# Cross-attention over text and box-masked image-prompt keys, with output projection

A Trainium2 kernel in raw Bass, and a series of changes to it. Each change is traced through the code, then its result is given.

A setup block transposes the context, streams 42 weight chunks through a ring of four slots, splits each into a hi and a lo part, forms keys, values and the box mask, and stores keys and values to scratch in DRAM. The main block then runs 16 groups of 512 queries, two per batch, with B = 8, KD = 5, KC = 8, KEYS = 64 and GT = 4. In each group `tensor` does transposes, and does scores and products as three hi/lo matmuls, `scalar` writes copies, hi parts and exponentials, and `vector` does lo parts, maxima, sums and outputs. `gpsimd` adds the mask, subtracts maxima, normalises, adds the bias to the residual and rebuilds `k_hi`, `k_lo`, `v_hi` and `v_lo` per batch, while `sync` loads and stores. Semaphores that count completions over the whole run order the engines, with thresholds computed from the group g and the batch b.

## The inputs

The reference program's inputs, by name, type and shape:

~~~text
x: float32 [8, 1024, 640]
ctx_2048: float32 [8, 64, 1024]
fside_Bx4x4_0: float32 [8, 4, 4]
L0_xattn_w_q: float32 [640, 640]
L0_xattn_w_k: float32 [1024, 640]
L0_xattn_w_v: float32 [1024, 640]
L0_xattn_w_k_ip: float32 [1024, 640]
L0_xattn_w_v_ip: float32 [1024, 640]
L0_xattn_w_out: float32 [640, 640]
L0_xattn_b_out: float32 [640]
~~~

## The kernel

This version passes the check below.

~~~python
from contextlib import ExitStack
import concourse.bass as bass
from concourse import mybir
F32 = mybir.dt.float32
F32R = mybir.dt.float32r
ACT = mybir.ActivationFunctionType
ALU = mybir.AluOpType
AX = mybir.AxisListType
P = 128
HEADS, DH = 20, 32
NIP = 8
BOXES = 4
NEG = -10000.0
GRID = 32
GQ = 512
GT = GQ // P
RING = 4
def attention_kernel(nc, x, ctx, bbox, w_q, w_k, w_v, w_k_ip, w_v_ip, w_out, b_out, grid_x, grid_y, out):
    B, S, D = x.shape
    KEYS, C = ctx.shape[1:]
    NTEXT = KEYS - NIP
    KD, KC = D // P, C // P
    NG = B * S // GQ
    GPB = S // GQ
    TPB = S // P
    HPT = P // DH
    PAIRS = HEADS // 2
    CW = HPT * KEYS
    SW = HEADS * KEYS
    UNITS = GT * SW // 512
    HALF = D // 2
    PB = 2 * NTEXT
    NPB = B // 2
    TT, TI = B * NTEXT, B * NIP
    SCALE = float(DH) ** -0.5
    x_g = x.rearrange("b (h t p) d -> (b h) p t d", t=GT, p=P)
    out_t = out.rearrange("b (h t p) d -> (b h) t p d", t=GT, p=P)
    k_scratch = nc.dram_tensor("k_scratch", (P, B, KD * KEYS), F32).ap()
    v_scratch = nc.dram_tensor("v_scratch", (B, KEYS, D), F32).ap()
    whole = ExitStack()
    with whole:
        def sb(name, shape, dt=F32, stack=whole):
            return stack.enter_context(nc.sbuf_tensor(name, shape, dt))
        def sem(name):
            return whole.enter_context(nc.semaphore(name))
        bank = [whole.enter_context(nc.psum_tensor(f"bank{i}", [P, 512], F32)) for i in range(8)]
        ident = sb("ident", [P, P])
        wq_hi, wq_lo = sb("wq_hi", [P, KD, D], F32R), sb("wq_lo", [P, KD, D], F32R)
        wo_hi, wo_lo = sb("wo_hi", [P, KD, D], F32R), sb("wo_lo", [P, KD, D], F32R)
        xin = sb("xin", [P, 2, GT, D])
        mask = sb("mask", [P, B * TPB, NIP])
        bias = sb("bias", [P, D])
        x_loaded = [sem("x_loaded0"), sem("x_loaded1")]
        small_loaded = sem("small_loaded")
        ident_zeroed, ident_made = sem("ident_zeroed"), sem("ident_made")
        setup = ExitStack()
        with setup:
            ctx_text = sb("ctx_text", [PB, NPB, C], F32, setup)
            ctx_ip = sb("ctx_ip", [TI, C], F32, setup)
            ctxT_hi = sb("ctxT_hi", [P, KC, TT + TI], F32R, setup)
            ctxT_lo = sb("ctxT_lo", [P, KC, TT + TI], F32R, setup)
            w_raw = sb("w_raw", [P, RING, D], F32, setup)
            w_hi = sb("w_hi", [P, RING, D], F32R, setup)
            w_lo = sb("w_lo", [P, RING, D], F32R, setup)
            k_all = sb("k_all", [P, B, KD, KEYS], F32, setup)
            k_ip = sb("k_ip", [P, D], F32, setup)
            v_text = sb("v_text", [PB, NPB, D], F32, setup)
            v_ip = sb("v_ip", [P, D], F32, setup)
            boxes = sb("boxes", [P, B * BOXES, 4], F32, setup)
            gx, gy = sb("gx", [P, 1], F32, setup), sb("gy", [P, TPB], F32, setup)
            in_x = sb("inside_x", [P, 2, B * BOXES], F32, setup)
            in_y = sb("inside_y", [P, 2, B * BOXES, TPB], F32, setup)
            inside = sb("inside", [P, B, BOXES, TPB], F32, setup)
            any_in = sb("any_in", [P, B, TPB], F32, setup)
            chunks = [(w, k) for w in (w_v, w_k, w_k_ip, w_v_ip) for k in range(KC)]
            KV_CHUNKS = len(chunks)
            chunks += [(w, k) for w in (w_q, w_out) for k in range(KD)]
            V0, K0, KI0, VI0 = (i * KC for i in range(4))
            WQ0, WO0 = KV_CHUNKS, KV_CHUNKS + KD
            def split_dst(c):
                if c < WQ0:
                    return w_hi[:, c % RING, :], w_lo[:, c % RING, :]
                if c < WO0:
                    return wq_hi[:, c - WQ0, :], wq_lo[:, c - WQ0, :]
                return wo_hi[:, c - WO0, :], wo_lo[:, c - WO0, :]
            ctx_loaded = sem("ctx_loaded")
            w_loaded = [sem(f"w_loaded{i}") for i in range(RING)]
            w_hi_done, w_lo_done, w_used = sem("w_hi_done"), sem("w_lo_done"), sem("w_used")
            ctxT_ready, ctxT_hi_done, ctxT_lo_done = sem("ctxT_ready"), sem("ctxT_hi_done"), sem("ctxT_lo_done")
            v_text_ready, k_text_ready = sem("v_text_ready"), sem("k_text_ready")
            k_ip_ready, v_ip_ready, k_ipT_ready = sem("k_ip_ready"), sem("v_ip_ready"), sem("k_ipT_ready")
            v_text_act, v_text_dve = sem("v_text_act"), sem("v_text_dve")
            k_text_act, k_text_dve = sem("k_text_act"), sem("k_text_dve")
            k_ip_act, k_ip_dve = sem("k_ip_act"), sem("k_ip_dve")
            v_ip_act, v_ip_dve, k_ipT_act = sem("v_ip_act"), sem("v_ip_dve"), sem("k_ipT_act")
            mask_step, scratch_stored = sem("mask_step"), sem("scratch_stored")
            with nc.Block() as block:
                @block.sync
                def _(sp):
                    pairs = ctx.rearrange("(i j) k c -> j k i c", j=2)
                    for j in range(2):
                        sp.dma_start(ctx_text[j * NTEXT:(j + 1) * NTEXT, :, :], pairs[j, 0:NTEXT, :, :]).then_inc(ctx_loaded, 16)
                    for b in range(B):
                        sp.dma_start(ctx_ip[b * NIP:(b + 1) * NIP, :], ctx[b, NTEXT:KEYS, :]).then_inc(ctx_loaded, 16)
                    for c, (w, k) in enumerate(chunks):
                        if c >= RING:
                            sp.wait_ge(w_lo_done, c - RING + 1)
                        sp.dma_start(w_raw[:, c % RING, :], w[k * P:(k + 1) * P, :]).then_inc(w_loaded[c % RING], 16)
                    v_pairs = v_scratch.rearrange("(i j) k d -> j k i d", j=2)
                    sp.wait_ge(v_text_act, NPB)
                    sp.wait_ge(v_text_dve, NPB)
                    for j in range(2):
                        sp.dma_start(v_pairs[j, 0:NTEXT, :, :], v_text[j * NTEXT:(j + 1) * NTEXT, :, :]).then_inc(scratch_stored, 16)
                    sp.wait_ge(v_ip_act, 1)
                    sp.wait_ge(v_ip_dve, 1)
                    for b in range(B):
                        sp.dma_start(v_scratch[b, NTEXT:KEYS, :], v_ip[P - TI + b * NIP:P - TI + (b + 1) * NIP, :]).then_inc(scratch_stored, 16)
                    sp.wait_ge(k_text_act, (KD + 1) // 2)
                    sp.wait_ge(k_text_dve, KD // 2)
                    sp.wait_ge(k_ipT_act, 2)
                    sp.dma_start(k_scratch.rearrange("p b n -> p (b n)"), k_all[:].rearrange("p b m k -> p (b m k)")).then_inc(scratch_stored, 16)
                    sp.wait_ge(scratch_stored, 16 * (3 + B))
                @block.gpsimd
                def _(pool):
                    nc.gpsimd.memset(ident[:], 0.0).then_inc(ident_zeroed, 1)
                    pool.wait_ge(ident_zeroed, 1)
                    nc.gpsimd.affine_select(out=ident[:], in_=ident[:], compare_op=ALU.not_equal, fill=1.0, base=0,
                                            pattern=[[-1, P]], channel_multiplier=1).then_inc(ident_made, 1)
                    for c in range(len(chunks)):
                        hi, lo = split_dst(c)
                        pool.wait_ge(w_hi_done, c + 1)
                        nc.gpsimd.tensor_tensor(lo, w_raw[:, c % RING, :], hi.bitcast(F32), ALU.subtract).then_inc(w_lo_done, 1)
                @block.scalar
                def _(act):
                    for u in range(2):
                        act.dma_start(xin[:, u, :, :], x_g[u]).then_inc(x_loaded[u], 16)
                    act.dma_start(bias[:], b_out.rearrange("(o d) -> o d", o=1).broadcast_to([P, D])).then_inc(small_loaded, 16)
                    act.dma_start(boxes[:].rearrange("p n f -> p (n f)"),
                                  bbox.rearrange("(o b) m f -> o (b m f)", o=1).broadcast_to([P, B * BOXES * 4])).then_inc(small_loaded, 16)
                    act.dma_start(gx[:], grid_x).then_inc(small_loaded, 16)
                    act.dma_start(gy[:], grid_y).then_inc(small_loaded, 16)
                    def round_chunk(c):
                        act.wait_ge(w_loaded[c % RING], 16 * (c // RING + 1))
                        if RING <= c < WQ0:
                            w, k = divmod(c - RING, KC)
                            if k == KC - 1:
                                act.wait_ge(*((v_text_ready, 2 * NPB), (k_text_ready, KD), (k_ip_ready, 2))[w])
                            else:
                                act.wait_ge(w_used, w * (KC - 1) + k + 1)
                        nc.scalar.activation(split_dst(c)[0], w_raw[:, c % RING, :], ACT.Copy).then_inc(w_hi_done, 1)
                    for k in range(KC):
                        act.wait_ge(ctxT_ready, k + 1)
                        nc.scalar.activation(ctxT_hi[:, k, :], bank[k][:], ACT.Copy).then_inc(ctxT_hi_done, 1)
                    for c in range(V0, K0 + RING):
                        round_chunk(c)
                    for i in range(NPB):
                        act.wait_ge(v_text_ready, 2 * i + 1)
                        nc.scalar.activation(v_text[:, i, 0:HALF], bank[2 * i][0:PB, 0:HALF], ACT.Copy).then_inc(v_text_act, 1)
                    for c in range(K0 + RING, KI0 + RING):
                        round_chunk(c)
                    for m in range(0, KD, 2):
                        act.wait_ge(k_text_ready, m + 1)
                        nc.scalar.activation(k_all[:, :, m, 0:NTEXT], bank[m][:, 0:TT].rearrange("p (b k) -> p b k", b=B),
                                             ACT.Copy, scale=SCALE).then_inc(k_text_act, 1)
                    for c in range(KI0 + RING, VI0 + RING):
                        round_chunk(c)
                    act.wait_ge(k_ip_ready, 1)
                    nc.scalar.activation(k_ip[:, 0:HALF], bank[5][:, 0:HALF], ACT.Copy).then_inc(k_ip_act, 1)
                    for c in range(VI0 + RING, len(chunks)):
                        round_chunk(c)
                    act.wait_ge(v_ip_ready, 1)
                    nc.scalar.activation(v_ip[:, 0:HALF], bank[7][:, 0:HALF], ACT.Copy).then_inc(v_ip_act, 1)
                    for n, (m0, m1) in enumerate(((0, KD - 1), (KD - 1, KD))):
                        act.wait_ge(k_ipT_ready, n + 1)
                        nc.scalar.activation(
                            k_all[:, :, m0:m1, NTEXT:KEYS].rearrange("p b m k -> p m b k"),
                            bank[1 + n][:, 0:(m1 - m0) * P].rearrange("p (m n) -> p m n", n=P)[:, :, P - TI:P].rearrange("p m (b k) -> p m b k", b=B),
                            ACT.Copy, scale=SCALE).then_inc(k_ipT_act, 1)
                @block.vector
                def _(dve):
                    for k in range(KC):
                        dve.wait_ge(ctxT_hi_done, k + 1)
                        nc.vector.tensor_tensor(ctxT_lo[:, k, :], bank[k][:], ctxT_hi[:, k, :].bitcast(F32), ALU.subtract).then_inc(ctxT_lo_done, 1)
                    steps = [0]
                    def step(ins):
                        ins.then_inc(mask_step, 1)
                        steps[0] += 1
                        dve.wait_ge(mask_step, steps[0])
                    def edge(f, cols=None):
                        e = boxes[:, :, f]
                        return e if cols is None else e.unsqueeze(2).broadcast_to([P, B * BOXES, cols])
                    dve.wait_ge(small_loaded, 64)
                    y_all = gy[:].unsqueeze(1).broadcast_to([P, B * BOXES, TPB])
                    nc.vector.tensor_scalar(in_x[:, 0, :], edge(0), gx[:, 0:1], None, ALU.is_le)
                    nc.vector.tensor_scalar(in_x[:, 1, :], edge(2), gx[:, 0:1], None, ALU.is_ge)
                    nc.vector.tensor_tensor(in_y[:, 0, :, :], y_all, edge(1, TPB), ALU.is_ge)
                    step(nc.vector.tensor_tensor(in_y[:, 1, :, :], y_all, edge(3, TPB), ALU.is_le))
                    step(nc.vector.tensor_tensor(in_x[:, 0, :], in_x[:, 0, :], in_x[:, 1, :], ALU.mult))
                    step(nc.vector.tensor_tensor(in_y[:, 0, :, :], in_y[:, 0, :, :], in_y[:, 1, :, :], ALU.mult))
                    ins_all = inside[:].rearrange("p b m t -> p (b m) t")
                    step(nc.vector.tensor_tensor(ins_all, in_y[:, 0, :, :], in_x[:, 0, :].unsqueeze(2).broadcast_to([P, B * BOXES, TPB]), ALU.mult))
                    step(nc.vector.tensor_reduce(any_in[:], inside[:].rearrange("p b m t -> p b t m"), AX.X, ALU.max))
                    mask_b = mask[:].rearrange("p (b t) k -> p b t k", b=B)
                    for n in range(BOXES):
                        nc.vector.tensor_scalar(mask_b[:, :, :, n], any_in[:], NEG, None, ALU.mult)
                        last = nc.vector.tensor_scalar(mask_b[:, :, :, BOXES + n], inside[:, :, n, :], 1.0, -NEG, ALU.subtract, ALU.mult)
                    step(last)
                    for i in range(NPB):
                        dve.wait_ge(v_text_ready, 2 * i + 2)
                        nc.vector.tensor_copy(v_text[:, i, HALF:D], bank[2 * i + 1][0:PB, 0:HALF]).then_inc(v_text_dve, 1)
                    for m in range(1, KD, 2):
                        dve.wait_ge(k_text_ready, m + 1)
                        nc.vector.tensor_scalar(k_all[:, :, m, 0:NTEXT], bank[m][:, 0:TT].rearrange("p (b k) -> p b k", b=B),
                                                SCALE, None, ALU.mult).then_inc(k_text_dve, 1)
                    dve.wait_ge(k_ip_ready, 2)
                    nc.vector.tensor_copy(k_ip[:, HALF:D], bank[6][:, 0:HALF]).then_inc(k_ip_dve, 1)
                    dve.wait_ge(v_ip_ready, 2)
                    nc.vector.tensor_copy(v_ip[:, HALF:D], bank[0][:, 0:HALF]).then_inc(v_ip_dve, 1)
                @block.tensor
                def _(pe):
                    pe.wait_ge(ident_made, 1)
                    pe.wait_ge(ctx_loaded, 16 * (2 + B))
                    for k in range(KC):
                        cols = slice(k * P, (k + 1) * P)
                        for i in range(NPB):
                            nc.tensor.transpose(bank[k][:, i * PB:(i + 1) * PB], ctx_text[:, i, cols], ident[0:PB, 0:PB])
                        nc.tensor.transpose(bank[k][:, TT:TT + TI], ctx_ip[:, cols], ident[0:TI, 0:TI]).then_inc(ctxT_ready, 1)
                    def three(dst, a_hi, a_lo, b_hi, b_lo, first, last):
                        nc.tensor.matmul(dst, a_hi, b_hi, start=first, stop=False)
                        nc.tensor.matmul(dst, a_hi, b_lo, start=False, stop=False)
                        return nc.tensor.matmul(dst, a_lo, b_hi, start=False, stop=last)
                    def tokens_times_w(c, toks, h, dst, first, last):
                        k, s, cols = c % KC, c % RING, slice(h * HALF, (h + 1) * HALF)
                        return three(dst, ctxT_hi[:, k, toks], ctxT_lo[:, k, toks], w_hi[:, s, cols], w_lo[:, s, cols], first, last)
                    pe.wait_ge(ctxT_lo_done, KC)
                    for k in range(KC):
                        pe.wait_ge(w_lo_done, V0 + k + 1)
                        for n in range(2 * NPB):
                            i, h = n // 2, n % 2
                            ins = tokens_times_w(V0 + k, slice(i * PB, (i + 1) * PB), h, bank[n][0:PB, 0:HALF], k == 0, k == KC - 1)
                            if k == KC - 1:
                                ins.then_inc(v_text_ready, 1)
                        if k < KC - 1:
                            ins.then_inc(w_used, 1)
                    for k in range(KC):
                        pe.wait_ge(w_lo_done, K0 + k + 1)
                        s = (K0 + k) % RING
                        for m in range(KD):
                            if k == 0:
                                pe.wait_ge(v_text_dve if m % 2 else v_text_act, m // 2 + 1)
                            rows = slice(m * P, (m + 1) * P)
                            ins = three(bank[m][:, 0:TT], w_hi[:, s, rows], w_lo[:, s, rows], ctxT_hi[:, k, 0:TT], ctxT_lo[:, k, 0:TT],
                                        k == 0, k == KC - 1)
                            if k == KC - 1:
                                ins.then_inc(k_text_ready, 1)
                        if k < KC - 1:
                            ins.then_inc(w_used, 1)
                    ip_toks = slice(TT + TI - P, TT + TI)
                    for k in range(KC):
                        pe.wait_ge(w_lo_done, KI0 + k + 1)
                        for h in range(2):
                            if k == 0:
                                pe.wait_ge(v_text_act if h else v_text_dve, NPB if h else NPB - 1)
                            ins = tokens_times_w(KI0 + k, ip_toks, h, bank[5 + h][:, 0:HALF], k == 0, k == KC - 1)
                            if k == KC - 1:
                                ins.then_inc(k_ip_ready, 1)
                        if k < KC - 1:
                            ins.then_inc(w_used, 1)
                    for k in range(KC):
                        pe.wait_ge(w_lo_done, VI0 + k + 1)
                        for h in range(2):
                            if k == 0:
                                pe.wait_ge(k_text_act if h else v_text_dve, 1 if h else NPB)
                            ins = tokens_times_w(VI0 + k, ip_toks, h, bank[0 if h else 7][:, 0:HALF], k == 0, k == KC - 1)
                            if k == KC - 1:
                                ins.then_inc(v_ip_ready, 1)
                        if k < KC - 1:
                            ins.then_inc(w_used, 1)
                    pe.wait_ge(k_ip_act, 1)
                    pe.wait_ge(k_ip_dve, 1)
                    pe.wait_ge(k_text_dve, 1)
                    pe.wait_ge(k_text_act, 2)
                    for m in range(KD):
                        ins = nc.tensor.transpose(bank[1 + m // (KD - 1)][:, m % (KD - 1) * P:(m % (KD - 1) + 1) * P], k_ip[:, m * P:(m + 1) * P], ident[:])
                        if m >= KD - 2:
                            ins.then_inc(k_ipT_ready, 1)
        res = sb("res", [P, 2, GT, D])
        xT_hi, xT_lo = sb("xT_hi", [P, KD, GQ], F32R), sb("xT_lo", [P, KD, GQ], F32R)
        pT_hi, pT_lo, PT_RING = xT_hi, xT_lo, KD
        qT_hi, qT_lo = sb("qT_hi", [P, KD, GQ], F32R), sb("qT_lo", [P, KD, GQ], F32R)
        prob = sb("prob", [P, GT * SW])
        oT_hi, oT_lo = sb("oT_hi", [P, KD, GQ], F32R), sb("oT_lo", [P, KD, GQ], F32R)
        zero = sb("zero", [P, 1])
        k_raw, v_raw = sb("k_raw", [P, KD, KEYS]), sb("v_raw", [P, D])
        k_hi, k_lo = sb("k_hi", [P, KD, HPT, KEYS], F32R), sb("k_lo", [P, KD, HPT, KEYS], F32R)
        v_hi, v_lo = sb("v_hi", [P, PAIRS * P], F32R), sb("v_lo", [P, PAIRS * P], F32R)
        top, total, inv = sb("top", [P, GT, 2, HEADS]), sb("total", [P, GT, 2, HEADS]), sb("inv", [P, GT, 2, HEADS])
        s_bank, t_bank, p_bank, o_bank = bank[0:2], bank[2:4], bank[4:6], bank[6:8]
        k_raw_loaded, v_raw_loaded = sem("k_raw_loaded"), sem("v_raw_loaded")
        kv_zeroed, k_built, v_built, k_hi_built, v_hi_built = (sem(n) for n in ("kv_zeroed", "k_built", "v_built", "k_hi_built", "v_hi_built"))
        score_ready, xT_ready, q_ready, pT_ready, pv_ready, out_ready = (
            sem(n) for n in ("score_ready", "xT_ready", "q_ready", "pT_ready", "pv_ready", "out_ready"))
        score_copied, xT_hi_done, q_hi_done, pT_hi_done, pv_hi_done, exp_done = (
            sem(n) for n in ("score_copied", "xT_hi_done", "q_hi_done", "pT_hi_done", "pv_hi_done", "exp_done"))
        xT_lo_done, q_lo_done, pT_lo_done, pv_lo_done, max_done, sum_done, inv_done, out_done = (
            sem(n) for n in ("xT_lo_done", "q_lo_done", "pT_lo_done", "pv_lo_done", "max_done", "sum_done", "inv_done", "out_done"))
        mask_added, max_subbed, prob_done, res_done = (sem(n) for n in ("mask_added", "max_subbed", "prob_done", "res_done"))
        stored = [sem("stored0"), sem("stored1")]
        def wait(eng, s, value):
            if not (isinstance(value, int) and value <= 0):
                eng.wait_ge(s, value)
        def units_for_tile(t):
            return -(-(t + 1) * SW // 512)
        def tile(t):
            return prob[:, t * SW:(t + 1) * SW].rearrange("p (h k) -> p h k", k=KEYS)
        SPANS = ((0, NTEXT), (NTEXT, KEYS))
        with nc.Block() as block:
            @block.sync
            def _(sp):
                def load_k(b):
                    wait(sp, k_built, HPT * b)
                    sp.dma_start(k_raw[:].rearrange("p m k -> p (m k)"), k_scratch[:, b, :]).then_inc(k_raw_loaded, 16)
                def load_v(b):
                    wait(sp, v_built, 4 * b)
                    for h in range(2):
                        sp.dma_start(v_raw[h * KEYS:(h + 1) * KEYS, :], v_scratch[b]).then_inc(v_raw_loaded, 16)
                def load_x(g, u):
                    sp.wait_ge(xT_ready, KD * (g + 1))
                    sp.wait_ge(res_done, g + 1)
                    sp.dma_start(xin[:, u, :, :], x_g[g + 2]).then_inc(x_loaded[u], 16)
                def store(g, u, t):
                    sp.wait_ge(out_done, 2 * GT * g + 2 * (t + 1))
                    sp.dma_start(out_t[g, t], res[:, u, t, :]).then_inc(stored[u], 16)
                def group(g, u, b, stores, loads_x, loads_kv):
                    if loads_kv and u == 0:
                        load_k(b + 1)
                    if loads_kv and u == 1:
                        load_v(b + 1)
                    if stores:
                        store(g - 1, 1 - u, 0)
                        store(g - 1, 1 - u, 1)
                    if loads_x:
                        load_x(g, u)
                    if stores:
                        store(g - 1, 1 - u, 2)
                        store(g - 1, 1 - u, 3)
                load_k(0)
                load_v(0)
                group(0, 0, 0, False, True, True)
                group(1, 1, 0, True, True, True)
                with sp.Fori(1, B - 1) as b:
                    group(2 * b, 0, b, True, True, True)
                    group(2 * b + 1, 1, b, True, True, True)
                group(NG - 2, 0, B - 1, True, False, False)
                group(NG - 1, 1, B - 1, True, False, False)
                for t in range(GT):
                    store(NG - 1, 1, t)
                for u in range(2):
                    sp.wait_ge(stored[u], 16 * GT * NG // 2)
            @block.gpsimd
            def _(pool):
                def build_k(b):
                    pool.wait_ge(k_raw_loaded, 16 * (b + 1))
                    wait(pool, score_ready, UNITS * GPB * b)
                    for j in range(HPT):
                        rows = slice(j * DH, (j + 1) * DH)
                        nc.gpsimd.tensor_tensor(k_hi[rows, :, j, :], k_raw[rows, :, :], zero[rows, :].unsqueeze(2).broadcast_to([DH, KD, KEYS]), ALU.add).then_inc(k_hi_built, 1)
                    pool.wait_ge(k_hi_built, HPT * (b + 1))
                    for j in range(HPT):
                        rows = slice(j * DH, (j + 1) * DH)
                        nc.gpsimd.tensor_tensor(k_lo[rows, :, j, :], k_raw[rows, :, :], k_hi[rows, :, j, :].bitcast(F32), ALU.subtract).then_inc(k_built, 1)
                    pool.wait_ge(k_built, HPT * (b + 1))
                def v_cols(v, j):
                    half = v[j * KEYS:(j + 1) * KEYS, :].rearrange("p (m c) -> p m c", c=2 * P)
                    return [half[:, :, i * (P + P // 2) + j * DH:i * (P + P // 2) + (j + 1) * DH] for i in range(2)]
                def v_src(j):
                    half = v_raw[j * KEYS:(j + 1) * KEYS, :].rearrange("p (m c) -> p m c", c=P)
                    return [half[:, :, i * P // 2 + j * DH:i * P // 2 + (j + 1) * DH] for i in range(2)]
                def build_v(b, g):
                    pool.wait_ge(v_raw_loaded, 32 * (b + 1))
                    wait(pool, pv_ready, KD * g)
                    for j in range(2):
                        for dst, src in zip(v_cols(v_hi, j), v_src(j)):
                            nc.gpsimd.tensor_tensor(dst, src, zero[j * KEYS:(j + 1) * KEYS, :].unsqueeze(2).broadcast_to([KEYS, KD, DH]), ALU.add).then_inc(v_hi_built, 1)
                    pool.wait_ge(v_hi_built, 4 * (b + 1))
                    for j in range(2):
                        for dst, src, hi in zip(v_cols(v_lo, j), v_src(j), v_cols(v_hi, j)):
                            nc.gpsimd.tensor_tensor(dst, src, hi.bitcast(F32), ALU.subtract).then_inc(v_built, 1)
                    pool.wait_ge(v_built, 4 * (b + 1))
                def add_mask(g, t):
                    pool.wait_ge(score_copied, UNITS * g + units_for_tile(t))
                    ip = tile(t)[:, :, NTEXT:KEYS]
                    m = mask[:, GT * g + t, :].unsqueeze(1).broadcast_to([P, HEADS, NIP])
                    nc.gpsimd.tensor_tensor(ip, ip, m, ALU.add).then_inc(mask_added, 1)
                def sub_max(g, t):
                    pool.wait_ge(max_done, GT * g + t + 1)
                    for n, (k0, k1) in enumerate(SPANS):
                        s = tile(t)[:, :, k0:k1]
                        m = top[:, t, n, :].unsqueeze(2).broadcast_to([P, HEADS, k1 - k0])
                        ins = nc.gpsimd.tensor_tensor(s, s, m, ALU.subtract)
                    ins.then_inc(max_subbed, 1)
                def normalise(g, t):
                    pool.wait_ge(inv_done, GT * g + t + 1)
                    for n, (k0, k1) in enumerate(SPANS):
                        s = tile(t)[:, :, k0:k1]
                        r = inv[:, t, n, :].unsqueeze(2).broadcast_to([P, HEADS, k1 - k0])
                        ins = nc.gpsimd.tensor_tensor(s, s, r, ALU.mult)
                    ins.then_inc(prob_done, 1)
                def residual(g, u, n):
                    pool.wait_ge(x_loaded[u], 16 * (n + 1))
                    wait(pool, stored[u], 16 * GT * n)
                    nc.gpsimd.tensor_tensor(res[:, u, :, :], xin[:, u, :, :], bias[:].unsqueeze(1).broadcast_to([P, GT, D]), ALU.add).then_inc(res_done, 1)
                def group(g, u, b, builds_v, builds_k):
                    add_mask(g, 0)
                    add_mask(g, 1)
                    sub_max(g, 0)
                    add_mask(g, 2)
                    sub_max(g, 1)
                    add_mask(g, 3)
                    sub_max(g, 2)
                    sub_max(g, 3)
                    if builds_v:
                        pool.wait_ge(max_subbed, GT * (g + 1))
                        build_v(b, g)
                    residual(g, u, b)
                    for t in range(GT):
                        normalise(g, t)
                    if builds_k:
                        pool.wait_ge(prob_done, GT * (g + 1))
                        build_k(b + 1)
                for buf in (k_hi[:].rearrange("p m j k -> p (m j k)"), k_lo[:].rearrange("p m j k -> p (m j k)"), v_hi[:], v_lo[:], zero[:]):
                    nc.gpsimd.memset(buf if buf.dtype == F32 else buf.bitcast(F32), 0.0).then_inc(kv_zeroed, 1)
                pool.wait_ge(kv_zeroed, 5)
                build_k(0)
                build_v(0, 0)
                group(0, 0, 0, False, False)
                group(1, 1, 0, False, True)
                with pool.Fori(1, B - 1) as b:
                    group(2 * b, 0, b, True, False)
                    group(2 * b + 1, 1, b, False, True)
                group(NG - 2, 0, B - 1, True, False)
                group(NG - 1, 1, B - 1, False, False)
            @block.scalar
            def _(act):
                def hi_part(ready, count, dst, src, done):
                    act.wait_ge(ready, count)
                    nc.scalar.activation(dst, src[:], ACT.Copy).then_inc(done, 1)
                def copy_scores(g, u):
                    act.wait_ge(score_ready, UNITS * g + u + 1)
                    nc.scalar.activation(prob[:, u * 512:(u + 1) * 512], s_bank[u % 2][:], ACT.Copy).then_inc(score_copied, 1)
                def exponentials(g, t):
                    act.wait_ge(max_subbed, GT * g + t + 1)
                    nc.scalar.activation(prob[:, t * SW:(t + 1) * SW], prob[:, t * SW:(t + 1) * SW], ACT.Exp).then_inc(exp_done, 1)
                def xT_part(g, k):
                    hi_part(xT_ready, KD * g + k + 1, xT_hi[:, k, :], t_bank[k % 2], xT_hi_done)
                def q_part(g, m):
                    hi_part(q_ready, KD * g + m + 1, qT_hi[:, m, :], p_bank[m % 2], q_hi_done)
                def pT_part(g, p):
                    hi_part(pT_ready, PAIRS * g + p + 1, pT_hi[:, p % PT_RING, :], t_bank[(p + 1) % 2], pT_hi_done)
                def pv_part(g, m):
                    hi_part(pv_ready, KD * g + m + 1, oT_hi[:, m, :], p_bank[(m + 1) % 2], pv_hi_done)
                def group(g, more):
                    for u in range(UNITS):
                        copy_scores(g, u)
                    exponentials(g, 0)
                    for k in range(KD):
                        if more:
                            xT_part(g + 1, k)
                        if k + 1 < GT:
                            exponentials(g, k + 1)
                    if more:
                        for m in range(KD):
                            q_part(g + 1, m)
                    for p in range(4):
                        pT_part(g, p)
                    for m in range(3):
                        pv_part(g, m)
                        pT_part(g, 2 * m + 4)
                        pT_part(g, 2 * m + 5)
                    pv_part(g, 3)
                    pv_part(g, 4)
                for k in range(KD):
                    xT_part(0, k)
                for m in range(KD):
                    q_part(0, m)
                group(0, True)
                group(1, True)
                with act.Fori(1, B - 1) as b:
                    group(2 * b, True)
                    group(2 * b + 1, True)
                group(NG - 2, True)
                group(NG - 1, False)
            @block.vector
            def _(dve):
                def lo_part(hi_done, count, dst, src, hi, done):
                    dve.wait_ge(hi_done, count)
                    nc.vector.tensor_tensor(dst, src[:], hi.bitcast(F32), ALU.subtract).then_inc(done, 1)
                def xT_part(g, k):
                    lo_part(xT_hi_done, KD * g + k + 1, xT_lo[:, k, :], t_bank[k % 2], xT_hi[:, k, :], xT_lo_done)
                def q_part(g, m):
                    lo_part(q_hi_done, KD * g + m + 1, qT_lo[:, m, :], p_bank[m % 2], qT_hi[:, m, :], q_lo_done)
                def pT_part(g, p):
                    s = p % PT_RING
                    lo_part(pT_hi_done, PAIRS * g + p + 1, pT_lo[:, s, :], t_bank[(p + 1) % 2], pT_hi[:, s, :], pT_lo_done)
                def pv_part(g, m):
                    lo_part(pv_hi_done, KD * g + m + 1, oT_lo[:, m, :], p_bank[(m + 1) % 2], oT_hi[:, m, :], pv_lo_done)
                def maxima(g, t):
                    dve.wait_ge(mask_added, GT * g + t + 1)
                    for n, (k0, k1) in enumerate(SPANS):
                        ins = nc.vector.tensor_reduce(top[:, t, n, :], tile(t)[:, :, k0:k1], AX.X, ALU.max)
                    ins.then_inc(max_done, 1)
                def sums(g, t):
                    dve.wait_ge(exp_done, GT * g + t + 1)
                    for n, (k0, k1) in enumerate(SPANS):
                        ins = nc.vector.tensor_reduce(total[:, t, n, :], tile(t)[:, :, k0:k1], AX.X, ALU.add)
                        ins.then_inc(sum_done, 1)
                    dve.wait_ge(sum_done, 2 * (GT * g + t + 1))
                    nc.vector.reciprocal(inv[:, t, :, :], total[:, t, :, :]).then_inc(inv_done, 1)
                def output(g, u, j):
                    t, h = j // 2, j % 2
                    r = res[:, u, t, h * HALF:(h + 1) * HALF]
                    if j == 0:
                        dve.wait_ge(res_done, g + 1)
                    dve.wait_ge(out_ready, 2 * GT * g + j + 1)
                    nc.vector.tensor_tensor(r, o_bank[h][:, 0:HALF], r, ALU.add).then_inc(out_done, 1)
                def group(g, u, before, more):
                    for t in range(GT):
                        maxima(g, t)
                    for k in range(KD):
                        if before:
                            output(g - 1, 1 - u, k)
                        if more:
                            xT_part(g + 1, k)
                        if k in (1, 2):
                            sums(g, k - 1)
                    for m in range(KD):
                        if more:
                            q_part(g + 1, m)
                        if m in (0, 1):
                            sums(g, m + 2)
                    pT_part(g, 0)
                    pT_part(g, 1)
                    if before:
                        output(g - 1, 1 - u, 5)
                    pT_part(g, 2)
                    pT_part(g, 3)
                    if before:
                        output(g - 1, 1 - u, 6)
                        output(g - 1, 1 - u, 7)
                    for m in range(3):
                        pv_part(g, m)
                        pT_part(g, 2 * m + 4)
                        pT_part(g, 2 * m + 5)
                    pv_part(g, 3)
                    pv_part(g, 4)
                for k in range(KD):
                    xT_part(0, k)
                for m in range(KD):
                    q_part(0, m)
                group(0, 0, False, True)
                group(1, 1, True, True)
                with dve.Fori(1, B - 1) as b:
                    group(2 * b, 0, True, True)
                    group(2 * b + 1, 1, True, True)
                group(NG - 2, 0, True, True)
                group(NG - 1, 1, True, False)
                for j in range(2 * GT):
                    output(NG - 1, 1, j)
            @block.tensor
            def _(pe):
                def three(dst, a_hi, a_lo, b_hi, b_lo, first, last):
                    nc.tensor.matmul(dst, a_hi, b_hi, start=first, stop=False)
                    nc.tensor.matmul(dst, a_hi, b_lo, start=False, stop=False)
                    return nc.tensor.matmul(dst, a_lo, b_hi, start=False, stop=last)
                def score_unit(g, u, b, new_batch):
                    wait(pe, score_copied, UNITS * g + u - 1)
                    if u == 0 and new_batch:
                        pe.wait_ge(k_built, HPT * (b + 1))
                    for half in range(2):
                        t, m = divmod(2 * u + half, KD)
                        if t == 0:
                            pe.wait_ge(q_lo_done, KD * g + m + 1)
                        q_cols = slice(t * P, (t + 1) * P)
                        flat = [k[:, m, :, :].rearrange("p j k -> p (j k)") for k in (k_hi, k_lo)]
                        ins = three(s_bank[u % 2][:, half * CW:(half + 1) * CW], qT_hi[:, m, q_cols], qT_lo[:, m, q_cols], *flat, True, True)
                    ins.then_inc(score_ready, 1)
                def x_transpose(g, u, n, k):
                    if k == 0:
                        pe.wait_ge(x_loaded[u], 16 * (n + 1))
                    if k < 2:
                        wait(pe, pT_lo_done, PAIRS * (g - 1))
                    else:
                        pe.wait_ge(xT_lo_done, KD * g + k - 1)
                    for t in range(GT):
                        ins = nc.tensor.transpose(t_bank[k % 2][:, t * P:(t + 1) * P], xin[:, u, t, k * P:(k + 1) * P], ident[:])
                    ins.then_inc(xT_ready, 1)
                def q_tile(g, m):
                    if m < 2:
                        wait(pe, pv_lo_done, KD * (g - 1))
                    else:
                        pe.wait_ge(q_lo_done, KD * g + m - 1)
                    cols = slice(m * P, (m + 1) * P)
                    for k in range(KD):
                        if m == 0:
                            pe.wait_ge(xT_lo_done, KD * g + k + 1)
                        ins = three(p_bank[m % 2][:], wq_hi[:, k, cols], wq_lo[:, k, cols], xT_hi[:, k, :], xT_lo[:, k, :], k == 0, k == KD - 1)
                    ins.then_inc(q_ready, 1)
                def p_transpose(g, p, more):
                    if p < 2:
                        wait(pe, xT_lo_done, KD * (g + 2) if more else KD * (g + 1))
                        if not more:
                            pe.wait_ge(pT_lo_done, PAIRS * g)
                    else:
                        pe.wait_ge(pT_lo_done, PAIRS * g + p - 1)
                    for t in range(GT):
                        if p == 0:
                            pe.wait_ge(prob_done, GT * g + t + 1)
                        src = prob[:, t * SW + p * P:t * SW + (p + 1) * P]
                        ins = nc.tensor.transpose(t_bank[(p + 1) % 2][:, t * P:(t + 1) * P], src, ident[:])
                    ins.then_inc(pT_ready, 1)
                def pv_tile(g, m, b, new_batch, more):
                    if m == 0 and new_batch:
                        pe.wait_ge(v_built, 4 * (b + 1))
                    if m < 2:
                        pe.wait_ge(q_lo_done, KD * (g + 2) if more else KD * (g + 1))
                        if not more:
                            pe.wait_ge(pv_lo_done, KD * g)
                    else:
                        pe.wait_ge(pv_lo_done, KD * g + m - 1)
                    pe.wait_ge(pT_lo_done, PAIRS * g + 2 * m + 2)
                    for i in range(2):
                        p = 2 * m + i
                        s, cols = p % PT_RING, slice(p * P, (p + 1) * P)
                        ins = three(p_bank[(m + 1) % 2][:], v_hi[:, cols], v_lo[:, cols], pT_hi[:, s, :], pT_lo[:, s, :], i == 0, i == 1)
                    ins.then_inc(pv_ready, 1)
                def out_half(g, j):
                    t, h = j // 2, j % 2
                    if j == 0:
                        pe.wait_ge(pv_lo_done, KD * (g + 1))
                    if j >= 2:
                        pe.wait_ge(out_done, 2 * GT * g + j - 1)
                    rows, cols = slice(t * P, (t + 1) * P), slice(h * HALF, (h + 1) * HALF)
                    for k in range(KD):
                        ins = three(o_bank[h][:, 0:HALF], oT_hi[:, k, rows], oT_lo[:, k, rows], wo_hi[:, k, cols], wo_lo[:, k, cols], k == 0, k == KD - 1)
                    ins.then_inc(out_ready, 1)
                def group(g, u, b, new_batch, n_next, before, more):
                    for n in range(UNITS):
                        score_unit(g, n, b, new_batch)
                    for k in range(KD):
                        if before:
                            out_half(g - 1, k)
                        if more:
                            x_transpose(g + 1, 1 - u, n_next, k)
                    if more:
                        for m in range(KD):
                            q_tile(g + 1, m)
                    p_transpose(g, 0, more)
                    p_transpose(g, 1, more)
                    if before:
                        out_half(g - 1, 5)
                    p_transpose(g, 2, more)
                    p_transpose(g, 3, more)
                    if before:
                        out_half(g - 1, 6)
                        out_half(g - 1, 7)
                    for m in range(3):
                        pv_tile(g, m, b, new_batch, more)
                        p_transpose(g, 2 * m + 4, more)
                        p_transpose(g, 2 * m + 5, more)
                    pv_tile(g, 3, b, new_batch, more)
                    pv_tile(g, 4, b, new_batch, more)
                for k in range(KD):
                    x_transpose(0, 0, 0, k)
                for m in range(KD):
                    q_tile(0, m)
                group(0, 0, 0, True, 0, False, True)
                group(1, 1, 0, False, 1, True, True)
                with pe.Fori(1, B - 1) as b:
                    group(2 * b, 0, b, True, b, True, True)
                    group(2 * b + 1, 1, b, False, b + 1, True, True)
                group(NG - 2, 0, B - 1, True, B - 1, True, True)
                group(NG - 1, 1, B - 1, False, B, True, False)
                for j in range(2 * GT):
                    out_half(NG - 1, j)
_INS = ["x", "ctx_2048", "fside_Bx4x4_0", "L0_xattn_w_q", "L0_xattn_w_k", "L0_xattn_w_v", "L0_xattn_w_k_ip",
        "L0_xattn_w_v_ip", "L0_xattn_w_out", "L0_xattn_b_out"]
def kernel(**inputs):
    import numpy as np
    import concourse.bacc as bacc
    from concourse.bass_utils import run_bass_kernel_spmd
    nc = bacc.Bacc("TRN2", target_bir_lowering=False, num_devices=1)
    arrays, args = {}, []
    for name in _INS:
        a = np.ascontiguousarray(inputs[name])
        arrays[f"in_{name}"] = a
        args.append(nc.dram_tensor(f"in_{name}", a.shape, mybir.dt.from_np(a.dtype), kind="ExternalInput").ap())
    seq = inputs["x"].shape[1]
    line = np.arange(GRID, dtype=np.float32) * np.float32(1.0 / (GRID - 1))
    n = np.arange(seq).reshape(seq // P, P).T
    for name, g in (("grid_x", line[n[:, 0:1] % GRID]), ("grid_y", line[n // GRID])):
        g = np.ascontiguousarray(g)
        arrays[name] = g
        args.append(nc.dram_tensor(name, g.shape, F32, kind="ExternalInput").ap())
    shape = tuple(inputs["x"].shape)
    args.append(nc.dram_tensor("out", shape, F32, kind="ExternalOutput").ap())
    attention_kernel(nc, *args)
    r = run_bass_kernel_spmd(nc, [arrays], core_ids=[0])
    return r.results[0]["out"]
~~~

## The check

Each version is built for the chip and then run in the instruction-level simulator with its race detector on. The run must end, and the outputs must be finite and agree with the reference within bounds. A version can fail by a data race (a PSUM bank conflict among them), a semaphore race, a deadlock, NaN or inf, wrong values, a read of memory that it has not written, or a refusal by the build. The simulator fills memory that was never written with NaN and refuses most reads of bytes that still belong to an earlier tile.

## Change 1, to the kernel above

~~~diff
--- before.py
+++ after.py
@@ -262,6 +262,8 @@
                             if k == 0:
                                 pe.wait_ge(v_text_act if h else v_text_dve, NPB if h else NPB - 1)
                             ins = tokens_times_w(KI0 + k, ip_toks, h, bank[5 + h][:, 0:HALF], k == 0, k == KC - 1)
+                            if k == 0 and h == 0:
+                                ins.then_inc(w_used, 1)
                             if k == KC - 1:
                                 ins.then_inc(k_ip_ready, 1)
                         if k < KC - 1:
@@ -272,6 +274,8 @@
                             if k == 0:
                                 pe.wait_ge(k_text_act if h else v_text_dve, 1 if h else NPB)
                             ins = tokens_times_w(VI0 + k, ip_toks, h, bank[0 if h else 7][:, 0:HALF], k == 0, k == KC - 1)
+                            if k == 0 and h == 0:
+                                ins.then_inc(w_used, 1)
                             if k == KC - 1:
                                 ins.then_inc(v_ip_ready, 1)
                         if k < KC - 1:
~~~

The change adds a `w_used` increment after the first half of the first `w_k_ip` chunk and of the first `w_v_ip` chunk. Two things are to be checked: whether the `w_used` counts awaited for `w_k_ip` slots imply that both halves have read `w_hi` and `w_lo`, and whether the same holds for any `w_v_ip` slot that `round_chunk` reuses.

`w_v` and `w_k` each raise `w_used` seven times, so the count is 14 when `w_k_ip` starts. Its first chunk, 16, sits in slot 0. The new line raises the count to 15 after h = 0, and the end of h = 1 makes it 16. `round_chunk(20)` also uses slot 0; there `divmod(16, KC)` gives w = 2 and k = 0, so `scalar` waits for 2 * 7 + 0 + 1 = 15. That is met when only columns 0 to 319 have been used. The h = 1 group still reads `w_hi[:, 0, 320:640]` in its first and third matmuls, and the activation writes the whole slot. Nothing orders that write after them. `gpsimd` follows on `w_hi_done` 21 and rewrites `w_lo`, which the second matmul of h = 1 reads.

Chunks 28 to 31 reuse the slots of `w_v_ip` chunks 24 to 27, with thresholds 22 to 25. The `w_k_ip` phase alone now ends at 14 + 1 + 7 = 22, so `round_chunk(28)` can write slot 0 before chunk 24 has been read. This second fault comes later, since `scalar` reaches chunk 20 first.

Verdict: it fails with a data race.

Result: the version failed with a data race.

~~~text
RaceCondition: Single-core race (core 0)
WRITE(w_hi) without proper synchronization with prior op READ(w_hi) which is PE instruction #358, but this WRITE is only synchronized with PE instructions through #355.
Prior Instruction I-853 :  PE Matmult out=[dt.float32@bank6_set:[[512, 128], [1, 320]]] in=[dt.float32r@w_hi_set+320:[[2560, 128], [1, 320]], dt.float32r@ctxT_lo_set+384:[[4096, 128], [1, 128]]] start_tensor_calc=False stop_tensor_calc=False tile_size=(128, 128) tile_position=(0, 0)  update:S[w_used]++1
Current Instruction I-348 : ACT Activation wait:S[w_used]>=15 out=[dt.float32r@w_hi_set:[[2560, 128], [1, 640]]] in=[dt.float32@w_raw_set:[[2560, 128], [1, 640]], 0, 1, 0] func=ActivationFunctionType.Copy  update:S[w_hi_done]++1
~~~

## Change 2, to the kernel above

~~~diff
--- before.py
+++ after.py
@@ -558,11 +558,9 @@
                 for m in range(KD):
                     q_part(0, m)
                 group(0, 0, False, True)
-                group(1, 1, True, True)
-                with dve.Fori(1, B - 1) as b:
-                    group(2 * b, 0, True, True)
-                    group(2 * b + 1, 1, True, True)
-                group(NG - 2, 0, True, True)
+                with dve.Fori(0, B - 1) as i:
+                    group(2 * i + 1, 1, True, True)
+                    group(2 * i + 2, 0, True, True)
                 group(NG - 1, 1, True, False)
                 for j in range(2 * GT):
                     output(NG - 1, 1, j)
@@ -575,7 +573,7 @@
                 def score_unit(g, u, b, new_batch):
                     wait(pe, score_copied, UNITS * g + u - 1)
                     if u == 0 and new_batch:
-                        pe.wait_ge(k_built, HPT * (b + 1))
+                        pe.wait_ge(k_built, b + 1)
                     for half in range(2):
                         t, m = divmod(2 * u + half, KD)
                         if t == 0:
~~~

The change regroups the `vector` loop into odd-even pairs of groups and lowers the `k_built` threshold in `score_unit` from `HPT * (b + 1)` to `b + 1`. Two things are to be checked: whether the new `dve.Fori` runs every group once, in order, with the right `u`, and whether all of a batch's `k_hi` and `k_lo` writes precede its first score matmul.

`dve.Fori(0, B - 1)` gives i from 0 to 6. Its body runs groups `2 * i + 1` with u = 1 and `2 * i + 2` with u = 0, that is 1 to 14, between group 0 and group 15. Each group runs once and in order, u is the parity of g, and the flags stay `True, True`. The first place holds.

`build_k(0)` writes four `k_hi` pieces, waits for `k_hi_built` 4, then writes four `k_lo` pieces of 32 rows, each raising `k_built` by one. `score_unit(0, 0, 0, True)` now waits for `k_built` 1, which one piece supplies. All of `k_hi` is in place by then. The second matmul of `three` reads `k_lo[:, 0, :, :]` on all 128 rows, though, and the pieces for j = 1 to 3, rows 32 to 127, are not covered. Its other wait, `q_lo_done`, comes from `vector` and covers no `gpsimd` write, so the read is unordered against the j = 1 write.

For batch 1 the threshold is 2, already met by the four increments of batch 0, so `build_k(1)` is not awaited either. Batch 0 comes first.

Verdict: it fails with a data race.

Result: the version failed with a data race.

~~~text
RaceCondition: Single-core race (core 0)
READ(k_lo) without proper synchronization with prior op WRITE(k_lo) which is Pool instruction #60, but this READ is only synchronized with Pool instructions through #59.
Prior Instruction I-1172 :  PL TensorTensor out=[dt.float32r@k_lo_set+41024:[[1280, 32], [256, 5], [1, 64]]] in=[dt.float32@k_raw_set+10240:[[320, 32], [1, 320]], dt.float32@k_hi_set+41024:[[1280, 32], [256, 5], [1, 64]]] op=AluOpType.subtract  update:S[k_built]++1
Current Instruction I-2830 :  PE Matmult out=[dt.float32@bank0_set:[[512, 128], [1, 256]]] in=[dt.float32r@k_lo_set:[[1280, 128], [1, 256]], dt.float32r@qT_hi_set:[[2560, 128], [1, 128]]] start_tensor_calc=False stop_tensor_calc=False tile_size=(128, 128) tile_position=(0, 0) 
~~~

## Change 3, to the kernel above

~~~diff
--- before.py
+++ after.py
@@ -347,10 +347,10 @@
                 load_k(0)
                 load_v(0)
                 group(0, 0, 0, False, True, True)
-                group(1, 1, 0, True, True, True)
-                with sp.Fori(1, B - 1) as b:
-                    group(2 * b, 0, b, True, True, True)
-                    group(2 * b + 1, 1, b, True, True, True)
+                with sp.Fori(0, B - 2) as i:
+                    group(2 * i + 1, 1, i, True, True, True)
+                    group(2 * i + 2, 0, i + 1, True, True, True)
+                group(NG - 3, 1, B - 2, True, True, True)
                 group(NG - 2, 0, B - 1, True, False, False)
                 group(NG - 1, 1, B - 1, True, False, False)
                 for t in range(GT):
@@ -434,11 +434,9 @@
                 build_k(0)
                 build_v(0, 0)
                 group(0, 0, 0, False, False)
-                group(1, 1, 0, False, True)
-                with pool.Fori(1, B - 1) as b:
-                    group(2 * b, 0, b, True, False)
-                    group(2 * b + 1, 1, b, False, True)
-                group(NG - 2, 0, B - 1, True, False)
+                with pool.Fori(0, B - 1) as i:
+                    group(2 * i + 1, 1, i, False, True)
+                    group(2 * i + 2, 0, i + 1, True, False)
                 group(NG - 1, 1, B - 1, False, False)
             @block.scalar
             def _(act):
@@ -484,11 +482,9 @@
                 for m in range(KD):
                     q_part(0, m)
                 group(0, True)
-                group(1, True)
-                with act.Fori(1, B - 1) as b:
-                    group(2 * b, True)
-                    group(2 * b + 1, True)
-                group(NG - 2, True)
+                with act.Fori(0, B - 1) as i:
+                    group(2 * i + 1, True)
+                    group(2 * i + 2, True)
                 group(NG - 1, False)
             @block.vector
             def _(dve):
@@ -558,11 +554,9 @@
                 for m in range(KD):
                     q_part(0, m)
                 group(0, 0, False, True)
-                group(1, 1, True, True)
-                with dve.Fori(1, B - 1) as b:
-                    group(2 * b, 0, True, True)
-                    group(2 * b + 1, 1, True, True)
-                group(NG - 2, 0, True, True)
+                with dve.Fori(0, B - 1) as i:
+                    group(2 * i + 1, 1, True, True)
+                    group(2 * i + 2, 0, True, True)
                 group(NG - 1, 1, True, False)
                 for j in range(2 * GT):
                     output(NG - 1, 1, j)
@@ -674,11 +668,9 @@
                 for m in range(KD):
                     q_tile(0, m)
                 group(0, 0, 0, True, 0, False, True)
-                group(1, 1, 0, False, 1, True, True)
-                with pe.Fori(1, B - 1) as b:
-                    group(2 * b, 0, b, True, b, True, True)
-                    group(2 * b + 1, 1, b, False, b + 1, True, True)
-                group(NG - 2, 0, B - 1, True, B - 1, True, True)
+                with pe.Fori(0, B - 1) as i:
+                    group(2 * i + 1, 1, i, False, i + 1, True, True)
+                    group(2 * i + 2, 0, i + 1, True, i + 1, True, True)
                 group(NG - 1, 1, B - 1, False, B, True, False)
                 for j in range(2 * GT):
                     out_half(NG - 1, j)
~~~

The change regroups the main loops of all five engines into odd-even pairs of groups, with different peeled groups before and after. Two things are to be checked: whether every engine still runs each group once, in order, with the same `u`, batch and flags, and whether the waits and slices now computed from `i`, such as `stored[u]` and `x_g[g + 2]`, take the right values.

`NG` is 16 and `B` is 8. `gpsimd`, `scalar`, `vector` and `tensor` run group 0, then i from 0 to 6 with groups `2 * i + 1` and `2 * i + 2`, that is 1 to 14, then group 15. `sync` takes i from 0 to 5 for groups 1 to 12, then `NG - 3` = 13, 14 and 15. Odd groups get u = 1 and batch i, even ones u = 0 and batch i + 1, which is g // 2 each time. In the loops odd groups build k, even ones build v, and `n_next` is i + 1 in both, the load number of group g + 1 in its `xin` half.

In `residual`, group 1 waits for `x_loaded[1]` 16 and `stored[1]` 0, which is met at once. Group 2 waits for `x_loaded[0]` 32 and `stored[0]` 64, the four stores of group 0. `x_g[g + 2]` reaches index 15 in group 13. `load_k(b + 1)` in groups 0 to 12 and `load_v(b + 1)` in 1 to 13 cover batches 1 to 7. Every threshold is a function of g and b, so six trips on `sync` against seven elsewhere alter none.

Verdict: it passes the check.

Result: the version passed the check.

## Change 4, on top of change 3

~~~diff
--- before.py
+++ after.py
@@ -318,15 +318,15 @@
             @block.sync
             def _(sp):
                 def load_k(b):
-                    wait(sp, k_built, HPT * b)
+                    wait(sp, k_built, b)
                     sp.dma_start(k_raw[:].rearrange("p m k -> p (m k)"), k_scratch[:, b, :]).then_inc(k_raw_loaded, 16)
                 def load_v(b):
-                    wait(sp, v_built, 4 * b)
+                    wait(sp, v_built, b)
                     for h in range(2):
                         sp.dma_start(v_raw[h * KEYS:(h + 1) * KEYS, :], v_scratch[b]).then_inc(v_raw_loaded, 16)
                 def load_x(g, u):
+                    sp.wait_ge(res_done, g + 1)
                     sp.wait_ge(xT_ready, KD * (g + 1))
-                    sp.wait_ge(res_done, g + 1)
                     sp.dma_start(xin[:, u, :, :], x_g[g + 2]).then_inc(x_loaded[u], 16)
                 def store(g, u, t):
                     sp.wait_ge(out_done, 2 * GT * g + 2 * (t + 1))
@@ -631,8 +631,7 @@
                     t, h = j // 2, j % 2
                     if j == 0:
                         pe.wait_ge(pv_lo_done, KD * (g + 1))
-                    if j >= 2:
-                        pe.wait_ge(out_done, 2 * GT * g + j - 1)
+                    wait(pe, out_done, 2 * GT * g + max(j - 1, 0))
                     rows, cols = slice(t * P, (t + 1) * P), slice(h * HALF, (h + 1) * HALF)
                     for k in range(KD):
                         ins = three(o_bank[h][:, 0:HALF], oT_hi[:, k, rows], oT_lo[:, k, rows], wo_hi[:, k, cols], wo_lo[:, k, cols], k == 0, k == KD - 1)
~~~

The change lowers the `k_built` and `v_built` thresholds in `load_k` and `load_v` to `b`, swaps two waits in `load_x`, and makes `out_half` always wait on `out_done`. Two things are to be checked: whether every `build_v` read of `v_raw` precedes the next `load_v` write, and whether every `build_k` read of `k_raw` precedes the next `load_k` write.

`load_v(b + 1)` runs in `sync`'s group 2b + 1 and now waits for `v_built` b + 1. Before it, in group 2b, `load_x` waits for `res_done` 2b + 1, raised by `residual(2b, ...)`. `gpsimd` issues that residual after `build_v(b, 2b)`, or `build_v(0, 0)` for batch 0, has ended on `v_built` 4(b + 1). Every read of `v_raw` is therefore finished, and this place holds. The swapped waits in `load_x` both still precede its DMA, and `out_half` only gains a wait.

`build_k(0)` reads `k_raw` in four `k_hi` writes and, after `k_hi_built` 4, in four `k_lo` writes that raise `k_built` one by one. `sync`'s group 0 opens with `load_k(1)`, which waits for `k_built` 1 where four pieces are owed. Before it stand only `load_k(0)` and `load_v(0)`, whose waits are skipped at 0. One piece satisfies the wait, and the DMA then overwrites all 128 partitions of `k_raw` while the j = 1 to 3 subtractions read rows 32 to 127. The write is unordered against the j = 1 read, and `k_lo` of batch 0 can take in keys of batch 1.

Verdict: it fails with a data race.

Result: the version failed with a data race.

~~~text
RaceCondition: Single-core race (core 0)
WRITE(k_raw) without proper synchronization with prior op READ(k_raw) which is Pool instruction #60, but this WRITE is only synchronized with Pool instructions through #59. The current op is SDMA packets on HWDGE queue of SP (qSPDynamicHW) engines 0,1,2,3,4,5,6,7,8,9,10,11,12,13,14,15 (#66 on engine 0).
Prior Instruction I-1172 :  PL TensorTensor out=[dt.float32r@k_lo_set+41024:[[1280, 32], [256, 5], [1, 64]]] in=[dt.float32@k_raw_set+10240:[[320, 32], [1, 320]], dt.float32@k_hi_set+41024:[[1280, 32], [256, 5], [1, 64]]] op=AluOpType.subtract  update:S[k_built]++1
[cut]
~~~
